# A change to a kernel

A Trainium2 kernel in raw Bass for eight cores. Each change is traced through the code before it is run; then its result is given, and at the end why.

## The inputs

From the reference program:

~~~python
kernel_name = 'mk_prb_d1_jaxref_1024_5eecd3'
~~~

The reference program's inputs, by name, type and shape, before any split over the cores:

~~~text
L0_attn_x: float32 [1, 16384, 1024]
L0_attn_Wk: float32 [1024, 1024]
L0_attn_bk: float32 [1024]
L0_attn_Wv: float32 [1024, 1024]
L0_attn_bv: float32 [1024]
L0_attn_Wq: float32 [1024, 1024]
L0_attn_bq: float32 [1024]
L0_attn_Wkp: float32 [1024, 1024]
L0_attn_bkp: float32 [1024]
L0_attn_Wqp: float32 [1024, 1024]
L0_attn_bqp: float32 [1024]
L0_attn_phase_scale: float32 [1024]
L0_attn_ln_g: float32 [1024]
L0_attn_ln_b: float32 [1024]
L0_attn_Wo: float32 [1024, 1024]
L0_attn_bo: float32 [1024]
L0_ffn_k0: bool [2048, 4096]
L0_ffn_k1: bool [4096, 4096]
L0_ffn_k2: bool [4096, 1024]
L0_ffn_s0: float32 []
L0_ffn_s1: float32 []
L0_ffn_s2: float32 []
~~~

## The kernel

This version passes the check below.

~~~python
import math
import numpy as np
import concourse.bass as bass
import concourse.mybir as mybir
from concourse.bass_utils import run_bass_kernel_spmd
F32 = mybir.dt.float32
F16 = mybir.dt.float16
BF16 = mybir.dt.bfloat16
FP8 = mybir.dt.float8e4
U8 = mybir.dt.uint8
I16 = mybir.dt.int16
I32 = mybir.dt.int32
AF = mybir.ActivationFunctionType
ALU = mybir.AluOpType
DT_SZ = {F32: 4, F16: 2, BF16: 2, FP8: 1, U8: 1, I16: 2, I32: 4}
NCORE = 8
S, D = 16384, 1024
TOK = S // NCORE
NG = TOK // 128
NT = 4
NU = 32
GT = 1024
DF = 4096
EPS = 1e-5
TURN = 6.283185
PM1 = 0xB8B8B8B8 - (1 << 32)
H2_SCALE = 1.0 / 256.0
SBUF_BASE = 16512
SBUF_TOP = 229344
def unit(u):
    return u // 16, u % 16 // 2, u // 16 * 2 + u % 2
UNIT_XT = {7 + i: 8 + i for i in range(8)}
U_BIAS, U_SUM = 17, 21
def wo_order():
    yield "s1", 0, 0
    for t in range(NT):
        for c in range(8):
            if t == 0 and c == 3:
                yield "s2", 0, 0
            if t + 1 < NT and c == 4:
                yield "s1", t + 1, 0
            if t + 1 < NT and c == 6:
                yield "s2", t + 1, 0
            yield "o", t, c
def bank_uses():
    uses, fills, before = {}, [0] * 8, [None] * 8
    def use(key, *banks):
        s = banks[0]
        fills[s] += 1
        old = {}
        for b in banks:
            if before[b] is not None:
                old[before[b][0]] = max(before[b][1], old.get(before[b][0], 0))
            before[b] = (s, fills[s])
        uses[key] = (banks, s, fills[s], sorted(old.items()))
    for h in range(2):
        for dc in range(8):
            use(("fuse", "k", h, dc), dc)
    use(("bias", "k"), 0)
    for g in range(4):
        use(("xt", g), 4 + g)
    for h in range(2):
        for dc in range(8):
            use(("fuse", "q", h, dc), dc)
    use(("bias", "q"), 0)
    for g in range(4, 8):
        use(("xt", g), g)
    for u in range(NU):
        if u in UNIT_XT:
            use(("xt", UNIT_XT[u]), 4 + u % 2)
        if u == U_BIAS:
            use(("wobias",), 4 + u % 2)
        use(("k", u), u % 2)
        use(("q", u), 2 + u % 2)
        use(("v", u), 4 + u % 2)
        if u == U_SUM:
            use(("wosum",), 6, 7)
        use(("l0", 0, u), 6, 7)
    n = 0
    for what, t, c in wo_order():
        if what == "o":
            use(("o", t, c), n % 6)
            n += 1
        else:
            use((what, t), 6 if what == "s1" else 7)
    n = 0
    for gr in range(2):
        if gr:
            for m in range(32):
                use(("l0", gr, m), 2 * (n % 4), 2 * (n % 4) + 1)
                n += 1
        for m in range(32):
            use(("l1", gr, m), 2 * (n % 4), 2 * (n % 4) + 1)
            n += 1
        for m in range(8):
            use(("l2", gr, m), 2 * (n % 4), 2 * (n % 4) + 1)
            n += 1
    return uses
def build():
    nc = bass.Bass("TRN2", target_bir_lowering=False)
    def din(name, shape, dtype):
        return nc.dram_tensor(name, list(shape), dtype, kind="ExternalInput").ap()
    x_fm = din("x_fm", [D, TOK], F32)
    x_tm = din("x_tm", [TOK, D], F32)
    wT_in = {"k": din("wkT", [128, 8192], F32), "q": din("wqT", [128, 8192], F32)}
    wp_in = {"k": din("w_kp", [128, 8192], F32), "q": din("w_qp", [128, 8192], F32)}
    wv_in = din("w_v", [8, 128, 1024], F32)
    wo_in = din("w_o", [128, 8192], F32)
    k0t_d = din("k0t", [32, 128, 1024], U8)
    k0b_d = din("k0b", [32, 128, 1024], U8)
    k1_d = din("k1t", [32, 128, 4096], U8)
    k2_d = din("k2t", [8, 128, 4096], U8)
    cols_d = din("cols_c", [128, 64], F32)
    bkq_d = din("bkq_c", [128, 24], F32)
    ident_d = din("ident_c", [128, 128], F32)
    out_d = nc.dram_tensor("out_fm", [D, TOK], F32, kind="ExternalOutput").ap()
    acc_d = nc.dram_tensor("acc_d", [D, TOK], F32, kind="Internal").ap()
    x_fm_v = x_fm.rearrange("(c p) t -> p c t", p=128)
    acc_v = acc_d.rearrange("(c p) t -> p c t", p=128)
    def sb(name, shape, dtype, off):
        per = int(np.prod(shape[1:])) * DT_SZ[dtype]
        assert off % 32 == 0 and SBUF_BASE + off + per <= SBUF_TOP, (name, off, per)
        return nc.alloc_sbuf_tensor_at(name, list(shape), dtype, offset=SBUF_BASE + off)
    O_XN, O_KQ, O_RET, O_H1, O_MISC = 0, 32768, 65536, 98304, 163840
    xn = sb("xn_sb", [128, 2, 8, GT], F16, O_XN)
    kq = sb("kq_sb", [128, 8, 2, 8, 128], BF16, O_KQ)
    ret = sb("ret_sb", [128, 2, 8, GT], BF16, O_RET)
    h1 = sb("h1_sb", [128, 32, GT], F16, O_H1)
    wT = {"k": sb("wkT_sb", [128, 8, 1024], BF16, O_H1), "q": sb("wqT_sb", [128, 8, 1024], BF16, O_H1 + 32768)}
    wp = {"k": sb("wkp_sb", [128, 8, 1024], BF16, O_H1 + 16384), "q": sb("wqp_sb", [128, 8, 1024], BF16, O_H1 + 49152)}
    O_TMP = O_MISC + 3776 + 256 + 4096 + 6144 + 3072
    xt = [sb(f"xt{g}", [128, 1024], F32, O_RET + 4096 * g if g < 7 else O_TMP + 26624 if g == 7
             else O_H1 + 32768 + 4096 * (g - 8)) for g in range(NG)]
    xntm = [sb(f"xntm{i}", [128, 1024], F16, O_RET + 28672 + 2048 * i) for i in range(2)]
    o = O_MISC
    ident = sb("ident_sb", [128, 128], F32, o)
    ident16 = sb("ident16_sb", [128, 128], F16, o + 512)
    ones = sb("ones_sb", [128, 128], BF16, o + 768)
    mask = sb("mask_sb", [128, 1024], BF16, o + 1024)
    cols = sb("cols_sb", [128, 64], F32, o + 3072)
    bkq16 = sb("bkq16_sb", [128, 24], BF16, o + 3328)
    tcols = sb("tcols_sb", [128, 96], F32, o + 3392)
    o += 3392 + 384
    stats = sb("stats_sb", [128, 2, 6], F32, o)
    mv = sb("mv_sb", [128, NG, 2], F32, o + 64)
    rstd = sb("rstd_sb", [128, NG], F32, o + 192)
    o += 256
    O_WV = o
    wv = [sb(f"wv{i}", [128, 8, 128], BF16, o + 2048 * i) for i in range(2)]
    o += 4096
    k0r = [sb(f"k0r{i}", [128, 2, 1024], U8, o + 2048 * i) for i in range(3)]
    o += 6144
    w0 = [sb(f"w0_{i}", [128, 8, 128], FP8, o + 1024 * i) for i in range(3)]
    o += 3072
    assert o == O_TMP
    th = [sb(f"th{i}", [128, 2, 512], F32, o + 4096 * i) for i in range(2)]
    o += 8192
    n16 = sb("n16", [128, 2, 512], I16, o)
    o += 2048
    cs = [sb(f"cs{i}", [128, 2, 2, 512], F16, o + 4096 * i) for i in range(2)]
    o += 8192
    vb = [sb(f"vb{i}", [128, 512], BF16, o + 1024 * i) for i in range(2)]
    o += 2048
    bnd = sb("bnd", [128, 2, 512], BF16, o)
    o += 2048
    mem = [sb(f"mem{i}", [128, 2, 512], F32, o + 4096 * i) for i in range(2)]
    o += 8192
    wo = sb("wo_sb", [128, 8, 1024], BF16, O_KQ)
    wor = sb("wo_raw", [128, 8, 1024], BF16, O_H1 + 49152)
    wsum = sb("wsum_sb", [128, 1024], F32, O_RET + 28672)
    ob = [sb(f"ob{i}", [128, 4, 512], F32, O_KQ + 16384 + 8192 * i) for i in range(2)]
    rsq = [sb(f"rsq{i}", [128, 8, 512], BF16, (O_KQ + 16384, O_TMP + 14336)[i]) for i in range(2)]
    mean2 = sb("mean2", [128, 512], F32, O_TMP)
    var2 = sb("var2", [128, 512], F32, O_TMP + 2048)
    rs2 = [sb(f"rs2_{i}", [128, 512], F32, O_TMP + 10240 + 2048 * i) for i in range(2)]
    po = [sb(f"po{i}", [128, 512], F32, O_TMP + 22528 + 2048 * i) for i in range(3)]
    h2 = sb("h2_sb", [128, 32, GT], F16, O_KQ)
    NKR = 6
    kr = [sb(f"kr{i}", [128, 32, 128], U8, O_TMP + (4096, 16384, 0, 8192, 12288, 20480)[i]) for i in range(NKR)]
    accb = [sb(f"accb{i}", [128, GT], F32, O_XN + 4096 * i) for i in range(4)]
    xr = [sb(f"xr{i}", [128, GT], F32, (O_WV, O_TMP + 24576)[i]) for i in range(2)]
    C = dict(bv=0, bkp=8, bqp=16, psn=24, lng=32, bo=40, s=48, eps=52, eps2=53, hpi=54)
    def col(nm, i=0):
        return cols[:, C[nm] + i:C[nm] + i + 1]
    T = dict(bk=0, bq=8, bwo=16, sg=24, ab=27, fin=30, sgh=31, sg0h=40, tmp=32, lnv=48)
    def tcol(nm, i=0, n=1):
        return tcols[:, T[nm] + i:T[nm] + i + n]
    PSP = [nc.alloc_psum_tensor(f"ps{i}", [128, 1024], F32) for i in range(4)]
    U = bank_uses()
    def bank(key):
        b = U[key][0]
        p = PSP[b[0] // 2]
        if len(b) == 2:
            return p[:]
        return p[:, (b[0] % 2) * 512:(b[0] % 2) * 512 + 512]
    def xn_t(c, t):
        return xn[:, t // 2, c, (t % 2) * 512:(t % 2) * 512 + 512]
    def ret_t(c, t):
        return ret[:, t // 2, c, (t % 2) * 512:(t % 2) * 512 + 512]
    sem = nc.alloc_semaphore
    filled = [sem(f"ps_filled{i}") for i in range(8)]
    drained = [sem(f"ps_drained{i}") for i in range(8)]
    d_cols, d_ident, d_b16 = sem("d_cols"), sem("d_ident"), sem("d_b16")
    d_wT = {w: [sem(f"d_w{w}T{i}") for i in range(4)] for w in "kq"}
    d_wp = {w: [sem(f"d_w{w}p{i}") for i in range(4)] for w in "kq"}
    d_xt = [sem(f"d_xt{g}") for g in range(NG)]
    d_wv = [sem(f"d_wv{i}") for i in range(2)]
    d_k0 = [sem(f"d_k0_{i}") for i in range(3)]
    d_wo = sem("d_wo")
    d_xr = [sem(f"d_xr{i}") for i in range(2)]
    d_acc = [sem(f"d_acc{i}") for i in range(2)]
    d_kr = [sem(f"d_kr{i}") for i in range(NKR)]
    d_ab = [sem(f"d_accb{i}") for i in range(4)]
    d_out = [sem(f"d_out{i}") for i in range(4)]
    r_const, r_scal, r_stat, r_mv = sem("r_const"), sem("r_scal"), sem("r_stat"), sem("r_mv")
    r_lnv, r_rstd, r_xntm = sem("r_lnv"), sem("r_rstd"), sem("r_xntm")
    r_turns, r_red, r_mul = sem("r_turns"), sem("r_red"), sem("r_mul")
    r_sin, r_abs, r_cos = sem("r_sin"), sem("r_abs"), sem("r_cos")
    r_bound, r_scan, r_comb, r_ret = sem("r_bound"), sem("r_scan"), sem("r_comb"), sem("r_ret")
    r_w0, r_diff, r_code = sem("r_w0"), sem("r_diff"), sem("r_code")
    r_wog, r_woc, r_po = sem("r_wog"), sem("r_woc"), sem("r_po")
    r_rsq, r_msq, r_var, r_lnv2, r_rs2 = sem("r_rsq"), sem("r_msq"), sem("r_var"), sem("r_lnv2"), sem("r_rs2")
    r_xres, r_acc = sem("r_xres"), sem("r_acc")
    r_kr = sem("r_kr")
    def take(e, key):
        for s, n in U[key][3]:
            e.wait_ge(drained[s], n)
        return bank(key)
    def full(e, key):
        e.wait_ge(filled[U[key][1]], U[key][2])
    def emptied(e, key):
        e.wait_ge(drained[U[key][1]], U[key][2])
    kr_n = {}
    for gr in range(2):
        for layer, nm in (("l1", 32), ("l2", 8)):
            for m in range(nm):
                kr_n[layer, gr, m] = len(kr_n)
    kr_keys = list(kr_n)
    def pe_prog(e):
        e.wait_ge(r_const, 4)
        def transpose_x(g):
            key = ("xt", g)
            ps = take(e, key).bitcast(F16)
            e.wait_ge(r_xntm, g + 1)
            for c in range(8):
                mm = e.matmul(ps[:, c * 128:c * 128 + 128], lhsT=xntm[g % 2][:, c * 128:c * 128 + 128],
                              rhs=ident16[:], is_transpose=True, start=True, stop=True)
            mm.then_inc(filled[U[key][1]], 1)
        for w in "kq":
            for kf in range(8):
                if kf % 2 == 0:
                    e.wait_ge(d_wT[w][kf // 2], 16)
                    e.wait_ge(d_wp[w][kf // 2], 16)
                for dc in range(8):
                    key = ("fuse", w, 0, dc)
                    ps = take(e, key) if kf == 0 else bank(key)
                    mm = e.matmul(ps, lhsT=wT[w][:, kf, dc * 128:dc * 128 + 128], rhs=wp[w][:, kf, 0:512],
                                  start=(kf == 0), stop=(kf == 7))
                    if kf == 7:
                        mm.then_inc(filled[U[key][1]], 1)
            for dc in range(8):
                key = ("fuse", w, 1, dc)
                ps = take(e, key)
                for kf in range(8):
                    mm = e.matmul(ps, lhsT=wT[w][:, kf, dc * 128:dc * 128 + 128], rhs=wp[w][:, kf, 512:1024],
                                  start=(kf == 0), stop=(kf == 7))
                mm.then_inc(filled[U[key][1]], 1)
            e.wait_ge(d_b16, 16)
            key = ("bias", w)
            ps = take(e, key)
            for c in range(8):
                for kf in range(8):
                    b = bkq16[:, (8 if w == "q" else 0) + kf:(8 if w == "q" else 0) + kf + 1]
                    mm = e.matmul(ps[:, c:c + 1], lhsT=wp[w][:, kf, c * 128:c * 128 + 128], rhs=b,
                                  start=(kf == 0), stop=(kf == 7))
            mm.then_inc(filled[U[key][1]], 1)
            for g in (range(4) if w == "k" else range(4, 8)):
                transpose_x(g)
        def layer0(gr, m):
            n = 32 * gr + m
            e.wait_ge(r_w0, n + 1)
            key = ("l0", gr, m)
            ps = take(e, key)
            for half in range(2):
                for kc in range(8):
                    mm = e.matmul(ps[:, half * 512:half * 512 + 512], lhsT=w0[n % 3][:, kc, :],
                                  rhs=xn_t(kc, 2 * gr + half), start=(kc == 0), stop=(kc == 7))
            mm.then_inc(filled[U[key][1]], 1)
        for dc in range(8):
            emptied(e, ("fuse", "k", 1, dc))
            emptied(e, ("fuse", "q", 1, dc))
        for u in range(NU):
            tp, c, t = unit(u)
            if u % 16 == 0:
                for g in range(8 * tp, 8 * tp + 8):
                    emptied(e, ("xt", g))
            if u in UNIT_XT:
                transpose_x(UNIT_XT[u])
            if u == U_BIAS:
                e.wait_ge(d_wo, 16)
                key = ("wobias",)
                ps = take(e, key)
                for n in range(8):
                    for kc in range(8):
                        mm = e.matmul(ps[:, n:n + 1], lhsT=wor[:, kc, n * 128:n * 128 + 128],
                                      rhs=bkq16[:, 16 + kc:17 + kc], start=(kc == 0), stop=(kc == 7))
                mm.then_inc(filled[U[key][1]], 1)
            for wi, nm in enumerate(("k", "q")):
                key = (nm, u)
                ps = take(e, key)
                for kc in range(8):
                    mm = e.matmul(ps, lhsT=kq[:, c, wi, kc, :], rhs=xn_t(kc, t), start=(kc == 0), stop=(kc == 7))
                mm.then_inc(filled[U[key][1]], 1)
            nv = u // 2
            e.wait_ge(d_wv[nv % 2], 16 * (nv // 2 + 1))
            key = ("v", u)
            ps = take(e, key)
            for kc in range(8):
                mm = e.matmul(ps, lhsT=wv[nv % 2][:, kc, :], rhs=xn_t(kc, t), start=(kc == 0), stop=(kc == 7))
            mm.then_inc(filled[U[key][1]], 1)
            if u == U_SUM:
                e.wait_ge(r_wog, 8)
                key = ("wosum",)
                ps = take(e, key)
                for h in range(2):
                    for kc in range(8):
                        mm = e.matmul(ps[:, h * 512:h * 512 + 512], lhsT=ones[:], rhs=wor[:, kc, h * 512:h * 512 + 512],
                                      start=(kc == 0), stop=(kc == 7))
                mm.then_inc(filled[U[key][1]], 1)
            layer0(0, u)
        for what, t, c in wo_order():
            key = (what, t, c) if what == "o" else (what, t)
            ps = take(e, key)
            if what == "s1":
                e.wait_ge(r_ret, 16 * (t // 2) + 15 + t % 2)
                for i in range(8):
                    mm = e.matmul(ps, lhsT=ones[:], rhs=ret_t(i, t), start=(i == 0), stop=(i == 7))
            elif what == "s2":
                e.wait_ge(r_rsq, t + 1)
                for i in range(8):
                    mm = e.matmul(ps, lhsT=ones[:], rhs=rsq[min(t, 1)][:, i, :], start=(i == 0), stop=(i == 7))
            else:
                if t == 0 and c == 0:
                    e.wait_ge(r_woc, 8)
                for kc in range(8):
                    mm = e.matmul(ps, lhsT=wo[:, kc, c * 128:c * 128 + 128], rhs=ret_t(kc, t),
                                  start=(kc == 0), stop=(kc == 7))
            mm.then_inc(filled[U[key][1]], 1)
        def layer(name, gr, m, h, below):
            key = (name, gr, m)
            n = kr_n[key]
            e.wait_ge(r_kr, n + 1)
            ps = take(e, key)
            w = kr[n % NKR][:].bitcast(FP8)
            for half in range(2):
                for kc in range(32):
                    if m == 0 and half == 0 and (kc == 0 or kc >= 28):
                        emptied(e, (below, gr, max(kc, 27)))
                    mm = e.matmul(ps[:, half * 512:half * 512 + 512], lhsT=w[:, kc, :],
                                  rhs=h[:, kc, half * 512:half * 512 + 512], start=(kc == 0), stop=(kc == 31))
            mm.then_inc(filled[U[key][1]], 1)
        for gr in range(2):
            if gr:
                for m in range(32):
                    layer0(gr, m)
            for m in range(32):
                layer("l1", gr, m, h1, "l0")
            for m in range(8):
                layer("l2", gr, m, h2, "l1")
    def relu(e, key, out, scale):
        full(e, key)
        e.activation(out, bank(key), AF.Relu, scale=scale).then_inc(drained[U[key][1]], 1)
    def act_prog(e):
        def fuse_evac(w, h):
            for dc in range(0, 8, 2):
                key = ("fuse", w, h, dc)
                full(e, key)
                e.activation(kq[:, 4 * h:4 * h + 4, 0 if w == "k" else 1, dc, :],
                             bank(key).rearrange("p (c n) -> p c n", c=4), AF.Identity).then_inc(drained[U[key][1]], 1)
        def ln_rstd(i, g0, g1):
            e.wait_ge(r_mv, g1)
            e.activation(tcol("lnv", g0, g1 - g0), mv[:, g0:g1, 1], AF.Ln, bias=col("eps")).then_inc(r_lnv, 1)
            e.wait_ge(r_lnv, i + 1)
            e.activation(rstd[:, g0:g1], tcol("lnv", g0, g1 - g0), AF.Exp, scale=-0.5).then_inc(r_rstd, 1)
        def xt_evac(g):
            key = ("xt", g)
            full(e, key)
            e.activation(xn[:, g // 8, :, (g % 8) * 128:(g % 8) * 128 + 128],
                         bank(key).bitcast(F16).rearrange("p (c t) -> p c t", c=8),
                         AF.Identity).then_inc(drained[U[key][1]], 1)
        e.wait_ge(d_cols, 16)
        ln_rstd(0, 0, 4)
        fuse_evac("k", 0)
        fuse_evac("k", 1)
        for g in range(4):
            xt_evac(g)
        ln_rstd(1, 4, 8)
        fuse_evac("q", 0)
        fuse_evac("q", 1)
        for g in range(4, 8):
            xt_evac(g)
        def tanh_kq(u):
            c = unit(u)[1]
            if u >= 2:
                e.wait_ge(r_cos, u - 1)
            for i, nm in enumerate(("k", "q")):
                key = (nm, u)
                full(e, key)
                e.activation(th[u % 2][:, i, :], bank(key), AF.Tanh,
                             bias=tcol("bk" if i == 0 else "bq", c)).then_inc(drained[U[key][1]], 1)
        def v_evac(u):
            c = unit(u)[1]
            key = ("v", u)
            full(e, key)
            if u >= 2:
                e.wait_ge(r_bound, u - 1)
            e.activation(vb[u % 2][:], bank(key), AF.Identity, bias=col("bv", c)).then_inc(drained[U[key][1]], 1)
        def sin_cos(u):
            e.wait_ge(r_red, u + 1)
            if u >= 2:
                e.wait_ge(r_comb, u - 1)
            e.activation(cs[u % 2][:, :, 1, :], th[u % 2][:], AF.Sin, scale=TURN).then_inc(r_sin, 1)
            e.activation(th[u % 2][:], th[u % 2][:], AF.Abs).then_inc(r_abs, 1)
            e.wait_ge(r_abs, u + 1)
            e.activation(cs[u % 2][:, :, 0, :], th[u % 2][:], AF.Sin, scale=-TURN, bias=col("hpi")).then_inc(r_cos, 1)
        def squares(t):
            e.wait_ge(r_ret, NU if t else 15)
            if t == 0:
                full(e, ("q", 27))
            if t >= 2:
                full(e, ("s2", t - 1))
            e.activation(rsq[min(t, 1)][:], ret[:, t // 2, :, (t % 2) * 512:(t % 2) * 512 + 512],
                         AF.Square).then_inc(r_rsq, 1)
        emptied(e, ("bias", "k"))
        emptied(e, ("bias", "q"))
        e.wait_ge(r_scal, 8)
        tanh_kq(0)
        v_evac(0)
        for u in range(NU):
            if u == 4:
                ln_rstd(2, 8, 16)
            if u + 1 in UNIT_XT:
                xt_evac(UNIT_XT[u + 1])
            if u + 1 == U_BIAS:
                key = ("wobias",)
                full(e, key)
                e.activation(tcol("bwo", 0, 8), bank(key)[:, 0:8], AF.Identity).then_inc(drained[U[key][1]], 1)
            if u >= 24:
                e.wait_ge(r_woc, u - 23)
            relu(e, ("l0", 0, u), h1[:, u, :], tcol("sg0h"))
            if u + 1 < NU:
                tanh_kq(u + 1)
            sin_cos(u)
            if u + 1 < NU:
                v_evac(u + 1)
            if u + 1 == U_SUM:
                key = ("wosum",)
                full(e, key)
                e.activation(wsum[:], bank(key), AF.Identity, scale=-1.0 / D).then_inc(drained[U[key][1]], 1)
            if u == 28:
                squares(0)
        def mean_of(t):
            full(e, ("s1", t))
            if t:
                e.wait_ge(r_var, t)
            e.activation(mean2[:], bank(("s1", t)), AF.Identity, scale=1.0 / D).then_inc(drained[U["s1", t][1]], 1)
        mean_of(0)
        for t in range(NT):
            if t + 1 < NT:
                squares(t + 1)
            e.wait_ge(r_var, t + 1)
            e.activation(var2[:], var2[:], AF.Ln, bias=col("eps2")).then_inc(r_lnv2, 1)
            e.wait_ge(r_lnv2, t + 1)
            if t >= 2:
                e.wait_ge(r_acc, 8 * (t - 1))
            e.activation(rs2[t % 2][:], var2[:], AF.Exp, scale=-0.5).then_inc(r_rs2, 1)
            if t + 1 < NT:
                mean_of(t + 1)
        for gr in range(2):
            if gr:
                for m in range(32):
                    relu(e, ("l0", gr, m), h1[:, m, :], tcol("sg0h"))
            for m in range(32):
                if gr == 0 and m == 0:
                    e.wait_ge(d_acc[0], 64)
                    e.wait_ge(d_acc[1], 64)
                relu(e, ("l1", gr, m), h2[:, m, :], tcol("sgh"))
            for m in range(8):
                n = 8 * gr + m
                emptied(e, ("l2", gr, m))
                e.dma_start(out_d[m * 128:m * 128 + 128, gr * GT:gr * GT + GT], accb[n % 4][:]).then_inc(d_out[n % 4], 16)
        for i in range(4):
            e.wait_ge(d_out[i], 64)
    def dve_prog(e):
        e.memset(ones[:], 1.0).then_inc(r_const, 1)
        e.memset(mask[:], 1.0).then_inc(r_const, 1)
        e.wait_ge(r_const, 2)
        e.memset(mask[:].rearrange("p (a b) -> p a b", b=64)[:, :, 0:1], 0.0).then_inc(r_const, 1)
        e.wait_ge(d_ident, 16)
        e.tensor_copy(ident16[:], ident[:]).then_inc(r_const, 1)
        def fuse_evac(w, h):
            for dc in range(1, 8, 2):
                key = ("fuse", w, h, dc)
                full(e, key)
                e.tensor_copy(kq[:, 4 * h:4 * h + 4, 0 if w == "k" else 1, dc, :],
                              bank(key).rearrange("p (c n) -> p c n", c=4)).then_inc(drained[U[key][1]], 1)
        def ln_stats(g):
            e.wait_ge(d_xt[g], 16)
            if g:
                e.wait_ge(r_mv, g)
            e.bn_stats(stats[:, 0, :], xt[g][:, 0:512]).then_inc(r_stat, 1)
            e.bn_stats(stats[:, 1, :], xt[g][:, 512:1024]).then_inc(r_stat, 1)
            e.wait_ge(r_stat, 2 * g + 2)
            e.bn_aggr(mv[:, g, :], stats[:]).then_inc(r_mv, 1)
        def ln_norm(g):
            e.wait_ge(r_rstd, g // 4 + 1 if g < 8 else 3)
            if g >= 2:
                full(e, ("xt", g - 2))
            e.tensor_scalar(xntm[g % 2][:], xt[g][:], mv[:, g, 0:1], rstd[:, g:g + 1],
                            op0=ALU.subtract, op1=ALU.mult).then_inc(r_xntm, 1)
        def bias_add(w):
            key = ("bias", w)
            full(e, key)
            e.tensor_tensor(tcol("b" + w, 0, 8), bank(key)[:, 0:8], cols[:, C["b" + w + "p"]:C["b" + w + "p"] + 8],
                            op=ALU.add).then_inc(drained[U[key][1]], 1)
        for g in range(4):
            ln_stats(g)
        e.wait_ge(d_cols, 16)
        s = cols[:, C["s"]:C["s"] + 3]
        psn = cols[:, C["psn"]:C["psn"] + 8]
        e.tensor_scalar(psn, psn, 1.0 / (2.0 * math.pi), None, op0=ALU.mult).then_inc(r_scal, 1)
        e.tensor_scalar(tcol("tmp", 0, 3), s, 0.0, None, op0=ALU.is_gt).then_inc(r_scal, 1)
        e.tensor_scalar(tcol("tmp", 3, 3), s, 0.0, None, op0=ALU.is_lt).then_inc(r_scal, 1)
        e.wait_ge(r_scal, 3)
        e.tensor_tensor(tcol("sg", 0, 3), tcol("tmp", 0, 3), tcol("tmp", 3, 3), op=ALU.subtract).then_inc(r_scal, 1)
        e.wait_ge(r_scal, 4)
        e.tensor_tensor(tcol("ab", 0, 3), tcol("sg", 0, 3), s, op=ALU.mult).then_inc(r_scal, 1)
        e.tensor_scalar(tcol("sgh"), tcol("sg", 1), H2_SCALE, None, op0=ALU.mult).then_inc(r_scal, 1)
        e.tensor_scalar(tcol("sg0h"), tcol("sg", 0), 0.5, None, op0=ALU.mult).then_inc(r_scal, 1)
        e.wait_ge(r_scal, 5)
        e.tensor_tensor(tcol("tmp", 6), tcol("ab", 0), tcol("ab", 1), op=ALU.mult).then_inc(r_mul, 1)
        e.wait_ge(r_mul, 1)
        e.scalar_tensor_tensor(tcol("fin"), tcol("tmp", 6), 8.0 / H2_SCALE, cols[:, C["s"] + 2:C["s"] + 3],
                               op0=ALU.mult, op1=ALU.mult).then_inc(r_scal, 1)
        ln_norm(0)
        ln_norm(1)
        for g in range(4, 8):
            ln_stats(g)
        fuse_evac("k", 0)
        fuse_evac("k", 1)
        bias_add("k")
        for g in range(2, 6):
            ln_norm(g)
        fuse_evac("q", 0)
        fuse_evac("q", 1)
        bias_add("q")
        ln_norm(6)
        ln_norm(7)
        def diff0(n):
            e.wait_ge(d_k0[n % 3], 32 * (n // 3 + 1))
            if n >= 3:
                full(e, ("l0", (n - 3) // 32, (n - 3) % 32))
            w = w0[n % 3][:].rearrange("p k n -> p (k n)").bitcast(I32)
            top, bot = k0r[n % 3][:, 0, :].bitcast(I32), k0r[n % 3][:, 1, :].bitcast(I32)
            e.tensor_tensor(w, top, bot, op=ALU.bitwise_xor).then_inc(r_diff, 1)
            e.wait_ge(r_diff, n + 1)
            e.scalar_tensor_tensor(w, bot, 1, w, op0=ALU.logical_shift_left, op1=ALU.bitwise_or).then_inc(r_code, 1)
            e.wait_ge(r_code, n + 1)
            e.tensor_scalar(w, w, 6, None, op0=ALU.logical_shift_left).then_inc(r_w0, 1)
        def turns(u):
            c = unit(u)[1]
            t = th[u % 2][:]
            emptied(e, ("k", u))
            emptied(e, ("q", u))
            e.tensor_scalar(n16[:], t, col("psn", c), None, op0=ALU.mult).then_inc(r_turns, 1)
            e.wait_ge(r_turns, u + 1)
            e.scalar_tensor_tensor(t, t, col("psn", c), n16[:], op0=ALU.mult, op1=ALU.subtract).then_inc(r_red, 1)
        def memory(u):
            m = mem[u % 2]
            emptied(e, ("v", u))
            e.wait_ge(r_cos, u + 1)
            e.tensor_tensor(bnd[:], vb[u % 2][:, None, :].to_broadcast([128, 2, 512]), cs[u % 2][:, 0, :, :],
                            op=ALU.mult).then_inc(r_bound, 1)
            e.wait_ge(r_bound, u + 1)
            if u >= 2:
                e.wait_ge(r_ret, u - 1)
            e.tensor_tensor_scan(m[:].rearrange("p a t -> p (a t)"), mask[:], bnd[:].rearrange("p a t -> p (a t)"),
                                 0.0, op0=ALU.mult, op1=ALU.add).then_inc(r_scan, 1)
            e.wait_ge(r_scan, u + 1)
            e.tensor_tensor(m[:], m[:], cs[u % 2][:, 1, :, :], op=ALU.mult).then_inc(r_comb, 1)
        for n in range(3):
            diff0(n)
        turns(0)
        for u in range(NU):
            if u < 4:
                ln_stats(8 + 2 * u)
                ln_stats(9 + 2 * u)
            if 5 <= u < 13:
                ln_norm(u + 3)
            if u + 1 < NU:
                turns(u + 1)
            if U_SUM < u < U_SUM + 4:
                emptied(e, ("wosum",))
                full(e, ("q", u + 1))
                for kc in range(3 * (u - U_SUM) - 3, min(3 * (u - U_SUM), 8)):
                    e.tensor_tensor(wo[:, kc, :], wor[:, kc, :], wsum[:], op=ALU.add).then_inc(r_woc, 1)
            memory(u)
            if u + 3 < 32:
                diff0(u + 3)
            if U_BIAS <= u < U_BIAS + 2:
                full(e, ("wobias",))
                for kc in range(4 * (u - U_BIAS), 4 * (u - U_BIAS) + 4):
                    e.tensor_scalar(wor[:, kc, :], wor[:, kc, :], col("lng", kc), None, op0=ALU.mult).then_inc(r_wog, 1)
        for n in range(32, 35):
            diff0(n)
        emptied(e, ("wobias",))
        e.tensor_tensor(tcol("bwo", 0, 8), tcol("bwo", 0, 8), cols[:, C["bo"]:C["bo"] + 8],
                        op=ALU.add).then_inc(r_mul, 1)
        def variance(t):
            emptied(e, ("s1", t))
            if t:
                e.wait_ge(r_rs2, t)
            e.tensor_tensor(var2[:], mean2[:], mean2[:], op=ALU.mult).then_inc(r_msq, 1)
            full(e, ("s2", t))
            e.wait_ge(r_msq, t + 1)
            e.scalar_tensor_tensor(var2[:], bank(("s2", t)), 1.0 / D, var2[:], op0=ALU.mult,
                                   op1=ALU.subtract).then_inc(drained[U["s2", t][1]], 1)
            emptied(e, ("s2", t))
            e.tensor_scalar(var2[:], var2[:], 0.0, None, op0=ALU.max).then_inc(r_var, 1)
        def scaled(n):
            t, c = n // 8, n % 8
            key = ("o", t, c)
            full(e, key)
            if c == 0:
                e.wait_ge(r_rs2, t + 1)
            if n == 2:
                e.wait_ge(r_ret, NU)
            if n >= 3:
                e.wait_ge(r_acc, n - 2)
            e.tensor_tensor(po[n % 3][:], bank(key), rs2[t % 2][:], op=ALU.mult).then_inc(drained[U[key][1]], 1)
        def residual(n):
            t, c = n // 8, n % 8
            h = n // 4
            if n == 0:
                e.wait_ge(r_mul, 2)
            if c % 4 == 0 and h >= 2:
                e.wait_ge(d_acc[h % 2], 16 * (h // 2))
            emptied(e, ("o", t, c))
            e.scalar_tensor_tensor(ob[h % 2][:, c % 4, :], po[n % 3][:], tcol("bwo", c), xn_t(c, t),
                                   op0=ALU.add, op1=ALU.add).then_inc(r_acc, 1)
        def signs(n):
            e.wait_ge(d_kr[n % NKR], 16 * (n // NKR + 1))
            w = kr[n % NKR][:].bitcast(I32)
            e.tensor_scalar(w, w, 7, PM1, op0=ALU.logical_shift_left, op1=ALU.bitwise_xor).then_inc(r_kr, 1)
        variance(0)
        scaled(0)
        for n in range(1, 32):
            scaled(n)
            residual(n - 1)
            if n == 29:
                signs(0)
            if n % 8 == 7 and n < 31:
                variance(n // 8 + 1)
        residual(31)
        def add_out(gr, m):
            n = 8 * gr + m
            key = ("l2", gr, m)
            full(e, key)
            e.wait_ge(r_xres, n + 1)
            e.scalar_tensor_tensor(accb[n % 4][:], bank(key), tcol("fin"), accb[n % 4][:], op0=ALU.mult,
                                   op1=ALU.add).then_inc(drained[U[key][1]], 1)
        for gr in range(2):
            if gr:
                for n in range(35, 64):
                    diff0(n)
            for m in range(0 if gr else 1, 32):
                signs(kr_n["l1", gr, m])
            for m in range(8):
                signs(kr_n["l2", gr, m])
                if m >= 4:
                    add_out(gr, m - 4)
            for m in range(4, 8):
                add_out(gr, m)
    def pool_prog(e):
        def load_v(n):
            if n >= 2:
                full(e, ("v", 2 * n - 3))
            e.dma_start(wv[n % 2][:].rearrange("p k n -> p (k n)"), wv_in[n % 8]).then_inc(d_wv[n % 2], 16)
        for w in "kq":
            for i in range(4):
                cs_ = slice(2048 * i, 2048 * i + 2048)
                e.dma_start(wT[w][:, 2 * i:2 * i + 2, :].rearrange("p k n -> p (k n)"),
                            wT_in[w][:, cs_]).then_inc(d_wT[w][i], 16)
                e.dma_start(wp[w][:, 2 * i:2 * i + 2, :].rearrange("p k n -> p (k n)"),
                            wp_in[w][:, cs_]).then_inc(d_wp[w][i], 16)
            if w == "k":
                e.dma_start(bkq16[:], bkq_d).then_inc(d_b16, 16)
        load_v(0)
        load_v(1)
        for u in range(NU):
            tp, c, t = unit(u)
            if u % 2 == 1 and u // 2 + 2 < 16:
                load_v(u // 2 + 2)
            if u == 12:
                e.wait_ge(r_xntm, 16)
                e.dma_start(wor[:].rearrange("p k n -> p (k n)"), wo_in).then_inc(d_wo, 16)
            e.wait_ge(r_comb, u + 1)
            e.tensor_tensor(ret_t(c, t), mem[u % 2][:, 0, :], mem[u % 2][:, 1, :], op=ALU.add).then_inc(r_ret, 1)
        def add_x(n):
            e.wait_ge(d_ab[n % 4], 16 * (n // 4 + 1))
            e.wait_ge(d_xr[n % 2], 16 * (n // 2 + 1))
            e.tensor_tensor(accb[n % 4][:], accb[n % 4][:], xr[n % 2][:], op=ALU.add).then_inc(r_xres, 1)
        for gr in range(2):
            for m in range(8):
                add_x(8 * gr + m)
    def sp_prog(e):
        e.dma_start(ident[:], ident_d).then_inc(d_ident, 16)
        e.dma_start(cols[:], cols_d).then_inc(d_cols, 16)
        def load_x(g):
            e.dma_start(xt[g][:], x_tm[g * 128:g * 128 + 128, :]).then_inc(d_xt[g], 16)
        def load_k0(n):
            m = n % 32
            if n >= 3:
                e.wait_ge(r_w0, n - 2)
            e.dma_start(k0r[n % 3][:, 0, :], k0t_d[m]).then_inc(d_k0[n % 3], 16)
            e.dma_start(k0r[n % 3][:, 1, :], k0b_d[m]).then_inc(d_k0[n % 3], 16)
        for g in range(8):
            load_x(g)
        for n in range(3):
            load_k0(n)
        full(e, ("bias", "q"))
        for g in range(8, NG):
            load_x(g)
        for n in range(3, 38):
            load_k0(n)
        def store_acc(h):
            e.wait_ge(r_acc, 4 * h + 4)
            c0, t = 4 * (h % 2), h // 2
            e.dma_start(acc_v[:, c0:c0 + 4, t * 512:t * 512 + 512], ob[h % 2][:]).then_inc(d_acc[h % 2], 16)
        def load_kr(key):
            n = kr_n[key]
            if n == 0:
                e.wait_ge(r_ret, NU)
            elif n == 1:
                full(e, ("s2", 3))
            elif n == 2:
                e.wait_ge(r_rs2, NT)
            elif n == 3:
                e.wait_ge(r_acc, 24)
            elif n < NKR:
                e.wait_ge(r_acc, 32)
            else:
                full(e, kr_keys[n - NKR])
            src = k1_d if key[0] == "l1" else k2_d
            e.dma_start(kr[n % NKR][:].rearrange("p k n -> p (k n)"), src[key[2]]).then_inc(d_kr[n % NKR], 16)
        def load_acc(gr, m):
            n = 8 * gr + m
            rows, ts = slice(m * 128, m * 128 + 128), slice(gr * GT, gr * GT + GT)
            if n == 0:
                e.wait_ge(d_acc[0], 64)
                e.wait_ge(d_acc[1], 64)
            if n >= 4:
                e.wait_ge(d_out[n % 4], 16 * (n // 4))
            e.dma_start(accb[n % 4][:], acc_d[rows, ts]).then_inc(d_ab[n % 4], 16)
            if n >= 2:
                e.wait_ge(r_xres, n - 1)
            e.dma_start(xr[n % 2][:], x_fm[rows, ts]).then_inc(d_xr[n % 2], 16)
        for h in range(8):
            store_acc(h)
            for n in {4: (0,), 5: (1,), 6: (2, 3), 7: (4, 5)}.get(h, ()):
                load_kr(kr_keys[n])
        for gr in range(2):
            if gr:
                for n in range(38, 64):
                    load_k0(n)
            for m in range(6 if gr == 0 else 0, 32):
                load_kr(("l1", gr, m))
            for m in range(8):
                load_kr(("l2", gr, m))
                load_acc(gr, m)
    with nc.Block() as block:
        block.tensor(pe_prog)
        block.scalar(act_prog)
        block.vector(dve_prog)
        block.gpsimd(pool_prog)
        block.sync(sp_prog)
    return nc
def _prep_shared(inputs):
    f = np.ascontiguousarray
    def arr(nm):
        return np.asarray(inputs[nm], dtype=np.float32)
    def chunked(v):
        return v.reshape(8, 128).T
    d = {}
    for k, nm in (("kp", "Wkp"), ("qp", "Wqp"), ("o", "Wo")):
        d[f"w_{k}"] = f(arr(f"L0_attn_{nm}").reshape(8, 128, 1024).transpose(1, 0, 2).reshape(128, 8192))
    for k, nm in (("wkT", "Wk"), ("wqT", "Wq")):
        d[k] = f(arr(f"L0_attn_{nm}").T.reshape(8, 128, 1024).transpose(1, 0, 2).reshape(128, 8192))
    d["w_v"] = f(arr("L0_attn_Wv").reshape(8, 128, 8, 128).transpose(2, 1, 0, 3).reshape(8, 128, 1024))
    cols = np.zeros((128, 64), np.float32)
    for i, nm in enumerate(("bv", "bkp", "bqp", "phase_scale", "ln_g", "bo")):
        cols[:, 8 * i:8 * i + 8] = chunked(arr(f"L0_attn_{nm}"))
    for i in range(3):
        cols[:, 48 + i] = arr(f"L0_ffn_s{i}")
    cols[:, 52] = EPS
    cols[:, 53] = EPS * D
    cols[:, 54] = math.pi / 2
    d["cols_c"] = cols
    d["bkq_c"] = f(np.concatenate([chunked(arr(f"L0_attn_{nm}")) for nm in ("bk", "bq", "ln_b")], axis=1))
    k0 = np.asarray(inputs["L0_ffn_k0"]).view(np.uint8)
    for nm, part in (("k0t", k0[:D]), ("k0b", k0[D:])):
        d[nm] = f(part.reshape(8, 128, 32, 128).transpose(2, 1, 0, 3).reshape(32, 128, 1024))
    for nm, key, mo in (("k1t", "L0_ffn_k1", 32), ("k2t", "L0_ffn_k2", 8)):
        k = np.asarray(inputs[key]).view(np.uint8)
        d[nm] = f(k.reshape(32, 128, mo, 128).transpose(2, 1, 0, 3).reshape(mo, 128, 4096))
    d["ident_c"] = np.eye(128, dtype=np.float32)
    return d
def kernel(**inputs):
    nc = build()
    shared = _prep_shared(inputs)
    x = np.asarray(inputs["L0_attn_x"], dtype=np.float32).reshape(S, D)
    in_maps = []
    for c in range(NCORE):
        xs = x[c * TOK:(c + 1) * TOK]
        m = dict(shared)
        m["x_tm"] = np.ascontiguousarray(xs)
        m["x_fm"] = np.ascontiguousarray(xs.T)
        in_maps.append(m)
    res = run_bass_kernel_spmd(nc, in_maps, core_ids=list(range(NCORE)))
    out = np.concatenate([r["out_fm"].T for r in res.results], axis=0)
    return out.reshape(1, S, D).astype(np.float32)
~~~

## The check

Each version is built for the chip and then run in the instruction-level simulator with its race detector on. The run must end, and the outputs must be finite and agree with the reference within bounds. A version can fail by a data race, a semaphore race, a deadlock, NaN or inf, wrong values, a read of memory that it has not written, or a refusal by the build. The simulator fills memory that was never written with NaN and refuses most reads of bytes that still belong to an earlier tile.

## Change 1, to the kernel above

~~~diff
--- before.py
+++ after.py
@@ -31,6 +31,12 @@
     return u // 16, u % 16 // 2, u // 16 * 2 + u % 2
 UNIT_XT = {7 + i: 8 + i for i in range(8)}
 U_BIAS, U_SUM = 17, 21
+NS = 8
+X_FIRST = 6
+UNIT_L0 = {}
+for _u in range(NU):
+    if (_u + 1) * (32 - NS) // NU > _u * (32 - NS) // NU:
+        UNIT_L0[_u] = NS + _u * (32 - NS) // NU
 def wo_order():
     yield "s1", 0, 0
     for t in range(NT):
@@ -53,18 +59,18 @@
                 old[before[b][0]] = max(before[b][1], old.get(before[b][0], 0))
             before[b] = (s, fills[s])
         uses[key] = (banks, s, fills[s], sorted(old.items()))
+    for g in range(8):
+        use(("xt", g), 4 + g % 4)
+    for m in range(NS):
+        use(("l0", 0, m), 2 * (m % 4), 2 * (m % 4) + 1)
     for h in range(2):
         for dc in range(8):
             use(("fuse", "k", h, dc), dc)
     use(("bias", "k"), 0)
-    for g in range(4):
-        use(("xt", g), 4 + g)
     for h in range(2):
         for dc in range(8):
             use(("fuse", "q", h, dc), dc)
     use(("bias", "q"), 0)
-    for g in range(4, 8):
-        use(("xt", g), g)
     for u in range(NU):
         if u in UNIT_XT:
             use(("xt", UNIT_XT[u]), 4 + u % 2)
@@ -75,7 +81,8 @@
         use(("v", u), 4 + u % 2)
         if u == U_SUM:
             use(("wosum",), 6, 7)
-        use(("l0", 0, u), 6, 7)
+        if u in UNIT_L0:
+            use(("l0", 0, UNIT_L0[u]), 6, 7)
     n = 0
     for what, t, c in wo_order():
         if what == "o":
@@ -126,9 +133,9 @@
     kq = sb("kq_sb", [128, 8, 2, 8, 128], BF16, O_KQ)
     ret = sb("ret_sb", [128, 2, 8, GT], BF16, O_RET)
     h1 = sb("h1_sb", [128, 32, GT], F16, O_H1)
-    wT = {"k": sb("wkT_sb", [128, 8, 1024], BF16, O_H1), "q": sb("wqT_sb", [128, 8, 1024], BF16, O_H1 + 32768)}
-    wp = {"k": sb("wkp_sb", [128, 8, 1024], BF16, O_H1 + 16384), "q": sb("wqp_sb", [128, 8, 1024], BF16, O_H1 + 49152)}
     O_TMP = O_MISC + 3776 + 256 + 4096 + 6144 + 3072
+    wT = {"k": sb("wkT_sb", [128, 8, 1024], BF16, O_H1 + 16384), "q": sb("wqT_sb", [128, 8, 1024], BF16, O_H1 + 49152)}
+    wp = {"k": sb("wkp_sb", [128, 8, 1024], BF16, O_H1 + 32768), "q": sb("wqp_sb", [128, 8, 1024], BF16, O_TMP)}
     xt = [sb(f"xt{g}", [128, 1024], F32, O_RET + 4096 * g if g < 7 else O_TMP + 26624 if g == 7
              else O_H1 + 32768 + 4096 * (g - 8)) for g in range(NG)]
     xntm = [sb(f"xntm{i}", [128, 1024], F16, O_RET + 28672 + 2048 * i) for i in range(2)]
@@ -246,6 +253,22 @@
                 mm = e.matmul(ps[:, c * 128:c * 128 + 128], lhsT=xntm[g % 2][:, c * 128:c * 128 + 128],
                               rhs=ident16[:], is_transpose=True, start=True, stop=True)
             mm.then_inc(filled[U[key][1]], 1)
+        def layer0(gr, m):
+            n = 32 * gr + m
+            e.wait_ge(r_w0, n + 1)
+            key = ("l0", gr, m)
+            ps = take(e, key)
+            for half in range(2):
+                for kc in range(8):
+                    mm = e.matmul(ps[:, half * 512:half * 512 + 512], lhsT=w0[n % 3][:, kc, :],
+                                  rhs=xn_t(kc, 2 * gr + half), start=(kc == 0), stop=(kc == 7))
+            mm.then_inc(filled[U[key][1]], 1)
+        for g in range(8):
+            transpose_x(g)
+        for g in range(4, 8):
+            emptied(e, ("xt", g))
+        for m in range(NS):
+            layer0(0, m)
         for w in "kq":
             for kf in range(8):
                 if kf % 2 == 0:
@@ -274,25 +297,13 @@
                     mm = e.matmul(ps[:, c:c + 1], lhsT=wp[w][:, kf, c * 128:c * 128 + 128], rhs=b,
                                   start=(kf == 0), stop=(kf == 7))
             mm.then_inc(filled[U[key][1]], 1)
-            for g in (range(4) if w == "k" else range(4, 8)):
-                transpose_x(g)
-        def layer0(gr, m):
-            n = 32 * gr + m
-            e.wait_ge(r_w0, n + 1)
-            key = ("l0", gr, m)
-            ps = take(e, key)
-            for half in range(2):
-                for kc in range(8):
-                    mm = e.matmul(ps[:, half * 512:half * 512 + 512], lhsT=w0[n % 3][:, kc, :],
-                                  rhs=xn_t(kc, 2 * gr + half), start=(kc == 0), stop=(kc == 7))
-            mm.then_inc(filled[U[key][1]], 1)
         for dc in range(8):
             emptied(e, ("fuse", "k", 1, dc))
             emptied(e, ("fuse", "q", 1, dc))
         for u in range(NU):
             tp, c, t = unit(u)
-            if u % 16 == 0:
-                for g in range(8 * tp, 8 * tp + 8):
+            if u == 16:
+                for g in range(8, NG):
                     emptied(e, ("xt", g))
             if u in UNIT_XT:
                 transpose_x(UNIT_XT[u])
@@ -327,7 +338,8 @@
                         mm = e.matmul(ps[:, h * 512:h * 512 + 512], lhsT=ones[:], rhs=wor[:, kc, h * 512:h * 512 + 512],
                                       start=(kc == 0), stop=(kc == 7))
                 mm.then_inc(filled[U[key][1]], 1)
-            layer0(0, u)
+            if u in UNIT_L0:
+                layer0(0, UNIT_L0[u])
         for what, t, c in wo_order():
             key = (what, t, c) if what == "o" else (what, t)
             ps = take(e, key)
@@ -389,16 +401,16 @@
                          bank(key).bitcast(F16).rearrange("p (c t) -> p c t", c=8),
                          AF.Identity).then_inc(drained[U[key][1]], 1)
         e.wait_ge(d_cols, 16)
-        ln_rstd(0, 0, 4)
-        fuse_evac("k", 0)
-        fuse_evac("k", 1)
-        for g in range(4):
-            xt_evac(g)
-        ln_rstd(1, 4, 8)
-        fuse_evac("q", 0)
-        fuse_evac("q", 1)
-        for g in range(4, 8):
-            xt_evac(g)
+        for i in range(2):
+            ln_rstd(i, 4 * i, 4 * i + 4)
+            for g in range(4 * i, 4 * i + 4):
+                xt_evac(g)
+        e.wait_ge(r_scal, 8)
+        for m in range(NS):
+            relu(e, ("l0", 0, m), h1[:, m, :], tcol("sg0h"))
+        for w in "kq":
+            fuse_evac(w, 0)
+            fuse_evac(w, 1)
         def tanh_kq(u):
             c = unit(u)[1]
             if u >= 2:
@@ -445,9 +457,11 @@
                 key = ("wobias",)
                 full(e, key)
                 e.activation(tcol("bwo", 0, 8), bank(key)[:, 0:8], AF.Identity).then_inc(drained[U[key][1]], 1)
-            if u >= 24:
-                e.wait_ge(r_woc, u - 23)
-            relu(e, ("l0", 0, u), h1[:, u, :], tcol("sg0h"))
+            if u in UNIT_L0:
+                m = UNIT_L0[u]
+                if m >= 24:
+                    e.wait_ge(r_woc, m - 23)
+                relu(e, ("l0", 0, m), h1[:, m, :], tcol("sg0h"))
             if u + 1 < NU:
                 tanh_kq(u + 1)
             sin_cos(u)
@@ -523,8 +537,6 @@
             full(e, key)
             e.tensor_tensor(tcol("b" + w, 0, 8), bank(key)[:, 0:8], cols[:, C["b" + w + "p"]:C["b" + w + "p"] + 8],
                             op=ALU.add).then_inc(drained[U[key][1]], 1)
-        for g in range(4):
-            ln_stats(g)
         e.wait_ge(d_cols, 16)
         s = cols[:, C["s"]:C["s"] + 3]
         psn = cols[:, C["psn"]:C["psn"] + 8]
@@ -542,20 +554,6 @@
         e.wait_ge(r_mul, 1)
         e.scalar_tensor_tensor(tcol("fin"), tcol("tmp", 6), 8.0 / H2_SCALE, cols[:, C["s"] + 2:C["s"] + 3],
                                op0=ALU.mult, op1=ALU.mult).then_inc(r_scal, 1)
-        ln_norm(0)
-        ln_norm(1)
-        for g in range(4, 8):
-            ln_stats(g)
-        fuse_evac("k", 0)
-        fuse_evac("k", 1)
-        bias_add("k")
-        for g in range(2, 6):
-            ln_norm(g)
-        fuse_evac("q", 0)
-        fuse_evac("q", 1)
-        bias_add("q")
-        ln_norm(6)
-        ln_norm(7)
         def diff0(n):
             e.wait_ge(d_k0[n % 3], 32 * (n // 3 + 1))
             if n >= 3:
@@ -567,6 +565,22 @@
             e.scalar_tensor_tensor(w, bot, 1, w, op0=ALU.logical_shift_left, op1=ALU.bitwise_or).then_inc(r_code, 1)
             e.wait_ge(r_code, n + 1)
             e.tensor_scalar(w, w, 6, None, op0=ALU.logical_shift_left).then_inc(r_w0, 1)
+        for g in range(4):
+            ln_stats(g)
+        for n in range(3):
+            diff0(n)
+        for g in range(4):
+            ln_norm(g)
+        for g in range(4, 8):
+            ln_stats(g)
+        for g in range(4, 8):
+            ln_norm(g)
+        for n in range(3, NS):
+            diff0(n)
+        for w in "kq":
+            fuse_evac(w, 0)
+            fuse_evac(w, 1)
+            bias_add(w)
         def turns(u):
             c = unit(u)[1]
             t = th[u % 2][:]
@@ -588,7 +602,7 @@
                                  0.0, op0=ALU.mult, op1=ALU.add).then_inc(r_scan, 1)
             e.wait_ge(r_scan, u + 1)
             e.tensor_tensor(m[:], m[:], cs[u % 2][:, 1, :, :], op=ALU.mult).then_inc(r_comb, 1)
-        for n in range(3):
+        for n in range(NS, NS + 3):
             diff0(n)
         turns(0)
         for u in range(NU):
@@ -605,8 +619,8 @@
                 for kc in range(3 * (u - U_SUM) - 3, min(3 * (u - U_SUM), 8)):
                     e.tensor_tensor(wo[:, kc, :], wor[:, kc, :], wsum[:], op=ALU.add).then_inc(r_woc, 1)
             memory(u)
-            if u + 3 < 32:
-                diff0(u + 3)
+            if u in UNIT_L0 and UNIT_L0[u] + 3 < 32:
+                diff0(UNIT_L0[u] + 3)
             if U_BIAS <= u < U_BIAS + 2:
                 full(e, ("wobias",))
                 for kc in range(4 * (u - U_BIAS), 4 * (u - U_BIAS) + 4):
@@ -686,6 +700,7 @@
             if n >= 2:
                 full(e, ("v", 2 * n - 3))
             e.dma_start(wv[n % 2][:].rearrange("p k n -> p (k n)"), wv_in[n % 8]).then_inc(d_wv[n % 2], 16)
+        e.wait_ge(d_xt[X_FIRST], 16)
         for w in "kq":
             for i in range(4):
                 cs_ = slice(2048 * i, 2048 * i + 2048)
@@ -726,12 +741,15 @@
             e.dma_start(k0r[n % 3][:, 1, :], k0b_d[m]).then_inc(d_k0[n % 3], 16)
         for g in range(8):
             load_x(g)
-        for n in range(3):
+            if g == 3:
+                for n in range(3):
+                    load_k0(n)
+        for n in range(3, NS + 3):
             load_k0(n)
         full(e, ("bias", "q"))
         for g in range(8, NG):
             load_x(g)
-        for n in range(3, 38):
+        for n in range(NS + 3, 38):
             load_k0(n)
         def store_acc(h):
             e.wait_ge(r_acc, 4 * h + 4)
~~~

### Trace

1. Hunks in order.
 - Constants `NS = 8`, `X_FIRST = 6`, and the map `UNIT_L0`.
 - `bank_uses`: transposes 0..7 and layer-0 blocks 0..7 come first; the unit loop uses `("l0", 0, UNIT_L0[u])`.
 - SBUF: `wT`/`wp` move to O_H1+16384, +32768, +49152 and O_TMP.
 - PE: `layer0` moves up, transposes and eight blocks come first, and the `u == 16` wait and guarded `layer0` follow.
 - ACT: a new prologue, and the relu in units is guarded, waiting `r_woc >= m - 23`.
 - DVE: a reordered prologue, with `diff0` shifted by NS.
 - Pool: a wait on `d_xt[6]`.
 - SP: `load_k0` is interleaved and its ranges shifted.

2. `UNIT_L0` by hand. The condition is (u+1)*24//32 > u*24//32.
 - u=0: 0 > 0, no. u=1: 1 > 0, block 8. u=2: block 9. u=3: block 10. u=4: 3 > 3, no. u=5: block 11.
 - u=11: 9 > 8, block 16. u=22: 552//32=17 > 528//32=16, block 8+16=24. u=31: block 8+23=31.
 - Units with u%4 != 0 carry blocks 8..31 without gaps.

3. Do the bank uses still follow PE order? PE issues xt 0..7, l0 0..7, fuse k, bias k, fuse q, bias q, then units, which matches `bank_uses`. l0 block 2 on banks 4,5 waits `drained[4] >= 2` and `drained[5] >= 2`, the evacuations of xt 4 and 5. Fuse k dc=1 waits `drained[0] >= 2`, the relu of block 4, whose pair holds bank 1. Each fill waits for the previous occupant of its bank, so neither a PSUM conflict nor a miscount arises.

4. Does the new SBUF layout collide?
 - `h1[:, 0:8]` covers O_H1..+16384, now free of weights.
 - `wT["k"]` covers h1 blocks 8..15. Block 8 is written by a relu after `full(("l0",0,8))`, and PE completes matmuls in program order as the Trainium skill's TensorE page states, so the fuse reads are over.
 - `wp["q"]` at O_TMP..+16384 lies under `th`, `n16`, `cs[0]` and the start of `cs[1]`. The first writer is `tanh_kq(0)`, behind `emptied(e, ("bias", "q"))`. `xt7` at +26624 is clear of it.
 - `xt8..15` overwrite `wp["k"]` and `wT["q"]`, but SP first passes `full(e, ("bias", "q"))`.

5. Does block 16, now relu'd at u=11, overwrite `xt8` before it is normalised? `ln_norm(8)` runs in DVE unit 5. PE unit 10 ran `transpose_x(11)` behind `r_xntm >= 12`, and block 16 is filled after that. Blocks 16..23 cover `xt8..11`, all read by then. It closes there.

6. Prologue liveness. DVE runs stats 0..3, `diff0` 0..2, norms 0..3, stats and norms 4..7, `diff0` 3..7. ACT runs `ln_rstd(0)`, evacuations 0..3, then `ln_rstd(1)` on `r_mv >= 8`. `ln_norm(2)` needs `full(("xt",0))`, which needs `r_xntm >= 1` and an empty bank 4. `transpose_x(4)` needs `drained[4] >= 1`, from `xt_evac(0)`. `r_scal` reaches 8 through its eight increments before the stats. `diff0(3)` needs k0 slot 0 at 64; `load_k0(3)` waits `r_w0 >= 1`, met by `diff0(0)`. The prologue drains. Pool's `d_xt[6] >= 16` is met by SP's seventh `load_x`.

7. k0 stream in the units. SP loads n=3..10 before the wait on bias q; DVE needs 8..10 right after the fuse evacuations, so they are there. `diff0(11)` at u=1 follows `load_k0(11)` with `r_w0 >= 9`, given by `diff0(8)`. Units u=1..27 reach `diff0(31)`; the loop 32..34 continues. No gap.

8. The wait `if m >= 24: e.wait_ge(r_woc, m - 23)`. h1 blocks 24..31 lie over `wor`, so the wait guards the read of `wor[kc]`. Formerly block m was unit m, so the first wait came at ACT unit 24; now block 24 is at unit 22. Where is `r_woc` produced? Only in DVE under `if U_SUM < u < U_SUM + 4`, that is u=22 (kc 0..2), 23 (3..5), 24 (6,7). Can unit 22 supply it in time?

9. DVE unit 22, in order: `if u + 1 < NU: turns(u + 1)`, i.e. `turns(23)`, then the `r_woc` block, then `memory(22)`. `turns(23)` begins with `emptied(e, ("k", 23))` and `emptied(e, ("q", 23))`. Those drains come from `tanh_kq(23)` on ACT alone.

10. ACT unit 22, in order: `e.wait_ge(r_woc, 1)`, relu of block 24, `tanh_kq(23)`, `sin_cos(22)`. So ACT holds `tanh_kq(23)` behind `r_woc >= 1`, while DVE holds the first `r_woc` increment behind `tanh_kq(23)`. Could an earlier unit supply either side? At ACT unit 21 the last tanh is `tanh_kq(22)`. At DVE unit 21 the guard `U_SUM < u` is false, so `r_woc` is 0. Could the drained count be met otherwise? k(23) is on bank 1 and its number counts every fill of that bank, so k(23)'s own drain is needed. Each queue's wait precedes its later instructions, so the cycle is closed on every schedule. In the old placing, ACT unit 24 needed 1 where DVE unit 22 had already given 3.

11. Remaining places. wosum at u=21 precedes block 23 on banks 6,7, and ACT evacuates wosum at the end of its unit 20 before block 23's relu, consistent with `take`. `squares(0)` and later phases sit past unit 22 and are not reached.

12. Forecast: the layout, banks and prologue hold, so no race or unwritten read is expected earlier. At unit 22 ACT waits for `r_woc >= 1` and DVE waits for k(23) to be drained, each behind the other. PE, Pool and SP then run dry, and the run stops as a deadlock, certain on every schedule.

Verdict before the run: it deadlocks (chance of passing: 2 in 100).

### Result

The version deadlocked.

~~~text
DeadlockException: Deadlock detected!
simulate(): machine quiescent with 5 timeline(s) still parked — deadlock:
  Core 0: ACT waits for DVE, DVE waits for ACT.
  Core 0: ACT is stuck at I-8999 (EventSemaphore, just before kernel.py:384): r_woc (Sem196) is 0 and must be >= 1. DVE I-10116 (TensorTensor, kernel.py:620) would add 1, but comes 7 instructions after I-10109, where DVE is stuck; 7 more instructions would add to it.
  Core 0: DVE is stuck at I-10109 (EventSemaphore, just before kernel.py:589): ps_drained1 (Sem109) is 15 and must be >= 16. ACT I-9004 (Activation, kernel.py:421) would add 1, but comes 5 instructions after I-8999, where ACT is stuck; 10 more instructions would add to it.
  Core 0: SP is stuck at I-11189 (EventSemaphore, just before kernel.py:740): r_w0 (Sem192) is 27 and must be >= 28. DVE I-10133 (TensorScalarPtr, kernel.py:567) would add 1, but comes 24 instructions after I-10109, where DVE is stuck; 36 more instructions would add to it.
  Core 0: PE is stuck at I-1956 (EventSemaphore, just before kernel.py:263): ps_drained6 (Sem114) is 25 and must be >= 26. ACT I-9001 (Activation, kernel.py:384) would add 1, but comes 2 instructions after I-8999, where ACT is stuck; 39 more instructions would add to it.
  Core 0: PL is stuck at I-11007 (EventSemaphore, just before kernel.py:723): r_comb (Sem190) is 22 and must be >= 23. DVE I-10126 (TensorTensor, kernel.py:604) would add 1, but comes 17 instructions after I-10109, where DVE is stuck; 9 more instructions would add to it.
~~~

## Trying a fix

Step 10 found it: ACT, before block 24's relu, needs `r_woc` at 1 (it is 0); DVE, in `turns(23)`, needs `ps_drained1` at 16 (it is 15). Issuing unit 22's `r_woc` adds before `turns(u + 1)` breaks the cycle and keeps `UNIT_L0`.

~~~diff
--- before.py
+++ after.py
@@ -612,6 +612,4 @@
             if 5 <= u < 13:
                 ln_norm(u + 3)
-            if u + 1 < NU:
-                turns(u + 1)
             if U_SUM < u < U_SUM + 4:
                 emptied(e, ("wosum",))
@@ -619,4 +617,6 @@
                 for kc in range(3 * (u - U_SUM) - 3, min(3 * (u - U_SUM), 8)):
                     e.tensor_tensor(wo[:, kc, :], wor[:, kc, :], wsum[:], op=ALU.add).then_inc(r_woc, 1)
+            if u + 1 < NU:
+                turns(u + 1)
             memory(u)
             if u in UNIT_L0 and UNIT_L0[u] + 3 < 32:
~~~

The moved adds wait for wosum's drain, given in ACT unit 20, and for `full(("q", 23))`. PE reaches q(23) using drains of k(21), q(21) and block 23, all before ACT unit 22. Counts 3, 6 and 8 then cover blocks 24 to 31. The `wo` writes keep both guards, so no race is added. The remaining risk is a fault in the phases that the deadlock hid; their bank counts and slots appear consistent. Chance of passing: 93 in 100.

The patched version passed the check.

The pass confirms that the cycle is gone and that the later phases complete in the simulator; the patched version was not run on a chip. It cures the fault: `UNIT_L0` and the `wor` wait stay. Units 23 and 24 are reordered too, though only unit 22 needed it; there `turns(u + 1)` loses its place ahead of the adds. On ACT, the relu could instead follow `tanh_kq(u + 1)`; that was not run.

## Why change 1 failed

The rule comes from the code and the message: each queue stops at its first unmet wait, so two queues hang when each keeps the increment that the other needs behind its own wait.

Before the change, block 24 stood at ACT unit 24, after DVE unit 22 had given 3, so the order of `turns(23)` and the adds did not matter.

The same waits would hang a chip (not run); the Trainium skill's page on debugging hangs names unsatisfiable semaphore waits as a hang cause.

The trace in hindsight. The forecast before the failing run was right, by the reported cause. Steps 8 to 10 decided it. One phrase of step 10 is false: the number of k(23) does not count every fill of bank 1, since blocks 0 and 4 fill that bank too and are counted on bank 0's semaphore; 4 fuse fills and 12 odd units make the 16. The conclusion that k(23)'s own drain is needed stands. Recounts agree: block 24 at u=22, block 16 at u=11, `diff0(31)` at u=27, eight `r_scal` increments, and `r_woc` given as 3, 3, 2. The failing run reached unit 22, so the prologue drains as step 6 argues. The patched version keeps the layout, the bank order, the k0 stream and block 16 at u=11, and its pass bears out steps 3, 4, 5 and 7 in the simulator, along with the later phases that step 11 left unreached. No step rested on left-out lines.

To carry over. When a change moves a block to an earlier loop unit, take each wait that travels with it and find the unit in which the other engine makes its increment, then check whether that increment itself sits, directly or through other queues, behind something that the waiting engine issues only after that wait, in the same unit or a later one.
